# A change to a kernel

A Trainium2 kernel in raw Bass. Each change is traced through the code before it is run; then its result is given, and at the end why.

## The inputs

From the reference program:

~~~python
kernel_name = 'mk_cond_seq_d2_seqx_r4_d7c5d6'
~~~

The reference program's inputs, by name, type and shape:

~~~text
x: float32 [64, 64, 512]
itok_B_17_1546: int32 [64]
itok_B_1_2: int32 [64]
_lenS: int32 [64]
L0_cond_Wq: float32 [512, 512]
L0_cond_Wk: float32 [512, 512]
L0_cond_Wv: float32 [512, 512]
L0_cond_Wp: float32 [512, 512]
L0_cond_bp: float32 [512]
L0_cond_cW1: float32 [512, 2048]
L0_cond_cb1: float32 [2048]
L0_cond_cW2: float32 [2048, 512]
L0_cond_cb2: float32 [512]
L0_cond_mW1: float32 [1024, 2048]
L0_cond_mb1: float32 [2048]
L0_cond_mW2: float32 [2048, 512]
L0_cond_mb2: float32 [512]
L1_cond_W_down: float32 [3, 512, 256]
L1_cond_b_down: float32 [3, 256]
L1_cond_W_up: float32 [3, 256, 512]
L1_cond_b_up: float32 [3, 512]
L1_cond_gamma: float32 [3, 512]
L1_cond_beta: float32 [3, 512]
~~~

## The kernel

This version passes the check below. Parts that the changes do not touch are left out, as marked.

~~~python
from contextlib import ExitStack
import concourse.bass as bass
from concourse import mybir
P = 128
F32 = mybir.dt.float32
F32R = mybir.dt.float32r
I32 = mybir.dt.int32
ALU = mybir.AluOpType
ACT = mybir.ActivationFunctionType
AX_X = mybir.AxisListType.X
B, S, D = 64, 64, 512
H = 4 * D
R, KD = 3, 256
TOK = 512
NT = B * S // TOK
BT = TOK // S
DC = D // P
JH = H // P
NP = TOK // P
SCALE = float(D) ** -0.5
LN_EPS = 1e-5
W1_STAGE, W1_RING, W2_RING = 4, 8, 2
W1_AHEAD = 4
QT, QA, QC, QM = DC, DC, JH, 2 * JH
Q_PRE = QT + QA + QC
Q_ITER = QT + QM + QA + QC
G_PRE = DC + DC + JH
G_ITER = DC + JH + DC + JH
LATE = B - BT
NG = 2 * R
NPAIR = B // 2 + 2 * ((R - 1) // 2)
NSLOT = 2 * NPAIR
UNROLL = 4
LOOPS = (NPAIR - 3) // UNROLL
CB1, MB1, BP, CB2, MB2 = 0, JH, 2 * JH, 2 * JH + DC, 2 * JH + 2 * DC
NBIAS = 2 * JH + 3 * DC
def program(nc, xT, xk, w1c, w1m, w2c, w2m, wqT, wkT, wvT, wp, bias, target, role,
            wd, wu, bd, bu, gamma, beta, out):
    wa_dram = nc.dram_tensor("wa_blocks", (2 * DC, P, D), F32).ap()
    z_dram = nc.dram_tensor("z_by_batch", (B, P, DC * S), F32).ap()
    ctx = ExitStack()
    with ctx:
        def sb(name, shape, dt=F32, on=ctx):
            return on.enter_context(nc.sbuf_tensor(name, shape, dt))
        def sem(name):
            return ctx.enter_context(nc.semaphore(name))
        def f32(ap):
            return ap.bitcast(F32)
        def hl(name, shape, on=ctx):
            return sb(name + "_hi", shape, F32R, on), sb(name + "_lo", shape, F32R, on)
# ... lines 51 to 56 left out
        first_t = sb("first_t", [1, NPAIR], I32)
        second_t = sb("second_t", [1, NPAIR], I32)
        role_t = sb("role_t", [1, NPAIR], I32)
# ... lines 60 to 77 left out
            before = sb("before", [B, B], on=tile0)
# ... lines 79 to 119 left out
        wd_hi, wd_lo = hl("wd", [P, R, DC, KD])
        wu_hi, wu_lo = hl("wu", [P, R, KD // P, D])
        with ExitStack() as staging:
            l1_st = sb("l1_st", [P, R, DC * KD], on=staging)
        z_hi, z_lo = hl("z", [P, 4, DC, P])
        zs = sb("zs", [P, 4, 2, DC, S])
        sb("zt_place", [P, 2, TOK])
        hs = sb("hs", [P, 2, KD])
        ht_hi, ht_lo = hl("ht", [P, 2, KD])
        yn = sb("yn", [P, 2, D])
        yg = sb("yg", [P, 2, D])
        sb("w2_end", [P, D])
        gam = sb("gam", [P, R, D])
        bet = sb("bet", [P, R, D])
        yo = sb("yo", [P, 2, D])
        st6 = sb("st6", [P, 6])
        mv = sb("mv", [P, 2])
        veps = sb("veps", [P, 2])
        negm = sb("negm", [P, 2])
        rstd = sb("rstd", [P, 2])
        nbias = sb("nbias", [P, 2])
        def bank(name):
            return ctx.enter_context(nc.psum_tensor(name, [P, 512], F32))
        hb = [bank("hb0"), bank("hb1")]
        acc = [bank(f"acc{c}") for c in range(DC)]
        sp_bank = bank("scores")
        y_bank = bank("yb")
        def s_parts(bank):
            return bank[:, 0:2 * P].rearrange("p (h n) -> p h n", h=2)
        def pt_part(bank):
            return bank[:, 2 * P:3 * P]
        def y_parts(bank):
            return bank[:].rearrange("p (c h n) -> p c h n", c=2, h=2)
        s_banks0 = [sp_bank, hb[1]]
        y_banks0 = [y_bank, hb[0]]
        d_ps = hb
        ht_ps = [sp_bank, y_bank]
        u_ps = acc
# ... lines 158 to 181 left out
        sort_in, sort_v, sort_mm, sorted_s = sem("roles_loaded"), sem("sort_vector"), sem("sort_mm"), sem("order_ready")
        l1_loaded, l1_hi, l1_lo = [sem("down_loaded"), sem("up_loaded")], sem("adapter_hi"), sem("adapter_lo")
        rows_loaded = sem("bias_rows_loaded")
        row_hi, row_lo, row_in = sem("bias_row_hi"), sem("bias_row_lo"), sem("bias_row_moved")
        gb_loaded, ones_s, mhalf_s = sem("gamma_beta_loaded"), sem("ones_ready"), sem("minus_half")
        zl = [sem(f"z_loaded{k}") for k in range(4)]
        zh_s, zl_s = sem("z_hi_split"), sem("z_lo_split")
        d_mm, gelu_s, ht_mm, ht_hi_s, ht_lo_s = sem("down_mm"), sem("gelu_done"), sem("ht_mm"), sem("ht_hi_ready"), sem("ht_lo_ready")
        u_mm, st_s, mv_s, ve_s = sem("up_mm"), sem("stats"), sem("mean_var"), sem("var_eps")
        rstd_s, nb_s, yn_s, yg_s, yo_s = sem("rstd"), sem("neg_mean_rstd"), sem("normalised"), sem("times_gamma"), sem("row_ready")
        a_stored = [sem("first_stored0"), sem("first_stored1")]
        b_stored = [sem("second_stored0"), sem("second_stored1")]
        zb_rows = zb[:].rearrange("p b c s -> p (b c s)").rearrange("p (k n) -> p k n", k=DC)
        def bcol(col):
            return bias_sb[:, col:col + 1]
        block = ctx.enter_context(nc.Block())
        @block.sync
        def _(sp):
            for k in range(DC):
                sp.dma_start(xr[:, k, :], wqT[:, k, :]).then_inc(qk_loaded[k], 16)
                sp.dma_start(zb_rows[:, k, :], wkT[:, k, :]).then_inc(qk_loaded[k], 16)
            sp.dma_start(x_st[:], xT[0]).then_inc(x0_loaded, 16)
            sp.dma_start(wv_st[:], wvT).then_inc(wv_loaded, 16)
            sp.dma_start(role_i[:], role).then_inc(sort_in, 16)
            sp.dma_start(bias_sb[:], bias).then_inc(const_in, 16)
            sp.dma_start(tgt_i[:], target.to_broadcast([P, B])).then_inc(const_in, 16)
            sp.wait_ge(qw_lo, 2 * DC)
# ... lines 209 to 216 left out
            sp.wait_ge(wa_stored, 32)
            def load_w1(q, k, src, reuse=True):
                if reuse:
                    sp.wait_ge(w1_lo_s, q - (W1_STAGE - 1))
                sp.dma_start(w1_st[:, k % W1_STAGE, :], src).then_inc(w1_loaded[k % W1_STAGE], 16)
            def load_w2(n, k, src, reuse=True):
                if reuse:
                    sp.wait_ge(w2_lo_s, n - (W2_RING - 1))
                sp.dma_start(w2_st[:, k % W2_RING, :], src).then_inc(w2_loaded[k % W2_RING], 16)
            def head(q, n_end, src, w2_last, w2_next):
                for c in range(W1_AHEAD):
                    load_w1(q + c, c, src[c])
                    if w2_last is w2c:
                        load_w2(n_end - 3 + c, JH - 3 + c, w2_last[JH - 3 + c] if c < 3 else w2_next[0])
                    elif c % 2:
                        load_w2(n_end - 1 + c // 2, JH - 1 + c // 2, w2_last[JH - 1] if c == 1 else w2_next[0])
            def body_m(q, n):
                for k in range(W1_AHEAD, QM):
                    load_w1(q + k, k, w1m[k])
                    if k % 2:
                        j = (k - W1_AHEAD) // 2 + 1
                        load_w2(n + j, j, w2m[j])
            def body_c(q, n):
                for k in range(W1_AHEAD, QC):
                    load_w1(q + k, k, w1c[k])
                    load_w2(n + k - 3, k - 3, w2c[k - 3], reuse=not (isinstance(n, int) and k - 3 < W2_RING))
# ... lines 243 to 246 left out
            with sp.Fori(0, NT - 1) as i:
# ... lines 248 to 256 left out
                body_c(q + QT + QM + QA, n + JH)
            q, n = (NT - 1) * Q_ITER + Q_PRE, (NT - 1) * 2 * JH + JH
            head(q, n, w1m, w2c, w2m)
            body_m(q, n)
            load_w2(n + JH - 1, JH - 1, w2m[JH - 1])
            n_end = n + JH
            def load_z(n, slot):
                for k, table in enumerate((first_t, second_t)):
                    b = sp.value_load(table[0:1, bass.ds(n, 1)], min_val=0, max_val=B - 1)
                    sp.dma_start(zs[:, slot, k, :, :].rearrange("p c s -> p (c s)"),
                                 z_dram[bass.ds(b, 1)].rearrange("o p f -> (o p) f")).then_inc(zl[slot], 16)
            def store_second(n, slot):
                b = sp.value_load(second_t[0:1, bass.ds(n, 1)], min_val=0, max_val=B - 1)
                dst = out[bass.ds(b, 1)].rearrange("o s d -> (o s) d")
                sp.wait_ge(yo_s, n + 1)
                sp.wait_ge(a_stored[slot], (n - slot) * 8 + 16)
                sp.dma_start(dst, yo[S:2 * S, slot, :]).then_inc(b_stored[slot], 16)
            sp.wait_ge(sorted_s, 3)
            sp.wait_ge(z_stored, (NT - 1) * 16)
            sp.wait_ge(xr_sum, NT * DC)
            sp.wait_ge(c_lo_s, NT * DC)
            for n in range(4):
                load_z(n, n)
            sp.wait_ge(w1_lo_s, q + QM)
            sp.wait_ge(w2_lo_s, n_end)
            sp.dma_start(gam[:], gamma.to_broadcast([P, R, D])).then_inc(gb_loaded, 16)
            sp.dma_start(bet[:], beta.to_broadcast([P, R, D])).then_inc(gb_loaded, 16)
            for n in range(2):
                sp.wait_ge(zl_s, n + 1)
                load_z(n + 4, n)
            def unit(m, u, load):
                if load:
                    sp.wait_ge(zl_s, m + 3)
                    load_z(m + 6, (u + 2) % 4)
                store_second(m, u % 2)
            sp.wait_ge(z_stored, NT * 16)
            sp_loops = (NPAIR - 6) // UNROLL
            with sp.Fori(0, sp_loops) as k:
                for u in range(UNROLL):
                    unit(k * UNROLL + u, u, True)
            for m in range(sp_loops * UNROLL, NPAIR):
                unit(m, m % 4, m + 6 < NPAIR)
            for s in range(2):
                uses = (NPAIR + 1 - s) // 2
                sp.wait_ge(b_stored[s], 16 * uses)
                sp.wait_ge(a_stored[s], 16 * uses)
        @block.gpsimd
        def _(pool):
            pool.dma_start(rows_f[:, 0:KD], bd).then_inc(rows_loaded, 16)
            pool.dma_start(rows_f[:, KD:KD + D], bu).then_inc(rows_loaded, 16)
            nc.gpsimd.memset(ident[:], 0.0).then_inc(pool_c, 1)
            nc.gpsimd.memset(before[:], 1.0).then_inc(pool_c, 1)
            nc.gpsimd.memset(mhalf[:], -0.5).then_inc(mhalf_s, 1)
            pool.wait_ge(pool_c, 2)
            pool.wait_ge(mhalf_s, 1)
            nc.gpsimd.affine_select(out=ident[:], in_=ident[:], compare_op=ALU.not_equal, fill=1.0,
                                    base=0, pattern=[[-1, P]], channel_multiplier=1).then_inc(pool_c, 1)
            nc.gpsimd.affine_select(out=before[:], in_=before[:], compare_op=ALU.is_gt, fill=0.0,
                                    base=0, pattern=[[1, B]], channel_multiplier=-1).then_inc(pool_c, 1)
            nc.gpsimd.iota(iota_p[:], pattern=[[P, DC]], base=0, channel_multiplier=1,
                           allow_small_or_imprecise_dtypes=True).then_inc(pool_c, 1)
            nc.gpsimd.iota(iota_f[:], pattern=[[1, NSLOT]], base=0, channel_multiplier=0,
                           allow_small_or_imprecise_dtypes=True).then_inc(pool_c, 1)
            nc.gpsimd.iota(even[:], pattern=[[2, B // 2]], base=0, channel_multiplier=0,
                           allow_small_or_imprecise_dtypes=True).then_inc(pool_c, 1)
            def load_xk(t, p):
                pool.dma_start(xk_st[:, p % 2, :], xk[bass.ds(t * NP + p, 1)].rearrange("o p d -> (o p) d")
                               ).then_inc(xk_loaded[p % 2], 16)
# ... lines 325 to 331 left out
            with pool.Fori(0, NT - 1) as i:
# ... lines 333 to 335 left out
                pool.wait_ge(x_lo_s, i * DC + 2 * DC)
                nxt = (i + 2) % NT
                pool.dma_start(x_st[:], xT[bass.ds(nxt, 1)].rearrange("o p c n -> (o p) c n")).then_inc(x_loaded, 16)
                pool.wait_ge(z_ready, i * DC + DC)
                pool.dma_start(z_dram[bass.ds(i * BT, BT)].rearrange("b p f -> p b f"),
                               zb[:].rearrange("p b c s -> p b (c s)")).then_inc(z_stored, 16)
                pool.wait_ge(z_stored, i * 16 + 16)
                pool.dma_start(xr[:], xT[bass.ds(i + 1, 1)].rearrange("o p c n -> (o p) c n")).then_inc(xr_loaded, 16)
            pool.wait_ge(x_lo_s, (NT + 1) * DC)
            pool.dma_start(l1_st[:], wd.rearrange("p r k n -> p r (k n)")).then_inc(l1_loaded[0], 16)
            pool.wait_ge(l1_lo, R)
            pool.dma_start(l1_st[:], wu.rearrange("p r k n -> p r (k n)")).then_inc(l1_loaded[1], 16)
            pool.wait_ge(z_ready, NT * DC)
            pool.dma_start(z_dram[(NT - 1) * BT:NT * BT].rearrange("b p f -> p b f"),
                           zb[:].rearrange("p b c s -> p b (c s)")).then_inc(z_stored, 16)
            def inverse_std(n, slot, reuse):
                pool.wait_ge(ve_s, n + 1)
                if reuse:
                    pool.wait_ge(yn_s, n - 1)
                nc.gpsimd.tensor_tensor(rstd[:, slot:slot + 1], veps[:, slot:slot + 1], mhalf[:],
                                        ALU.pow).then_inc(rstd_s, 1)
                pool.wait_ge(rstd_s, n + 1)
                nc.gpsimd.tensor_tensor(nbias[:, slot:slot + 1], negm[:, slot:slot + 1], rstd[:, slot:slot + 1],
                                        ALU.mult).then_inc(nb_s, 1)
            def store_first(n, slot):
                b = pool.value_load(first_t[0:1, bass.ds(n, 1)], min_val=0, max_val=B - 1)
                dst = out[bass.ds(b, 1)].rearrange("o s d -> (o s) d")
                pool.wait_ge(yo_s, n + 1)
                pool.dma_start(dst, yo[0:S, slot, :]).then_inc(a_stored[slot], 16)
            inverse_std(0, 0, False)
            inverse_std(1, 1, False)
            store_first(0, 0)
            with pool.Fori(0, LOOPS) as k:
                for u in range(UNROLL):
                    inverse_std(k * UNROLL + (2 + u), u % 2, True)
                    store_first(k * UNROLL + (1 + u), (1 + u) % 2)
            for n in range(LOOPS * UNROLL + 2, NPAIR):
                inverse_std(n, n % 2, True)
                store_first(n - 1, (n - 1) % 2)
            store_first(NPAIR - 1, (NPAIR - 1) % 2)
            for s in range(2):
                pool.wait_ge(a_stored[s], 16 * ((NPAIR + 1 - s) // 2))
        @block.scalar
        def _(act):
            for k in range(DC):
                act.wait_ge(qk_loaded[k], 32)
                nc.scalar.copy(t_hi[:, k, :], xr[:, k, :]).then_inc(qw_hi, 1)
                nc.scalar.copy(y_hi[:, k, :], zb_rows[:, k, :]).then_inc(qw_hi, 1)
            def product(m):
                act.wait_ge(wa_mm, m + 1)
                if m == DC:
                    act.wait_ge(w1_lo_s, DC)
                    act.wait_ge(wa_stored, 16)
                k = m % DC
                nc.scalar.copy(w1_st[:, :, k * P:(k + 1) * P],
                               acc[k][:].rearrange("p (j n) -> p j n", j=DC)).then_inc(wa_out, 1)
            def split_w1(q, k):
                if isinstance(q, int) and q < 2 * DC:
                    act.wait_ge(wa_out, DC if q < DC else 2 * DC)
                else:
                    act.wait_ge(w1_loaded[k % W1_STAGE], (q - 2 * DC - k % W1_STAGE) * (16 // W1_STAGE) + 16)
                nc.scalar.copy(w1_hi[:, k % W1_RING, :], w1_st[:, k % W1_STAGE, :]).then_inc(w1_hi_s, 1)
            def split_w2(n, k):
                act.wait_ge(w2_loaded[k % W2_RING], (n - k % W2_RING) * (16 // W2_RING) + 16)
                act.wait_ge(acc_mm, n - 1)
                nc.scalar.copy(w2_hi[:, k % W2_RING, :], w2_st[:, k % W2_RING, :]).then_inc(w2_hi_s, 1)
            def split_x(t, c):
                if isinstance(t, int) and t == 0:
                    act.wait_ge(x0_loaded, 16)
                else:
                    act.wait_ge(x_loaded, t * 16)
                nc.scalar.copy(x_hi[:, c, :], x_st[:, c, :]).then_inc(x_hi_s, 1)
            def softmax(m):
                act.wait_ge(nmx_s, m + 1)
                for k in range(2):
                    r = slice(k * S, (k + 1) * S)
                    ins = nc.scalar.activation(pe_[r, r], s_sb[r, :], ACT.Exp, bias=nmx[r, :], scale=SCALE,
                                               accum_out=rs[r, :])
                ins.then_inc(exp_s, 1)
            def split_xk(m, p):
                act.wait_ge(xk_loaded[p % 2], (m - p % 2) * 8 + 16)
                nc.scalar.copy(xk_hi[:], xk_st[:, p % 2, :]).then_inc(xk_hi_s, 1)
            def split_pt(m, bank):
                act.wait_ge(pt_mm, m + 1)
                nc.scalar.copy(pt_hl[:, 0], pt_part(bank)).then_inc(pt_hi_s, 1)
            def split_y(m, p, h):
                act.wait_ge(y_sum, m * 2 + h + 1)
                nc.scalar.copy(y_hi[:, 2 * h:2 * h + 2, p * P:(p + 1) * P], y_sb[:, 2 * h:2 * h + 2]).then_inc(y_hi_s, 1)
# ... lines 424 to 433 left out
            def stage_a(g, q, pos):
                for c in range(DC):
                    act.wait_ge(h_mm, g + c + 1)
                    nc.scalar.activation(a_hi[:, c, :], hb[c % 2][:], ACT.Identity,
                                         bias=bcol(BP + c)).then_inc(h_hi_s, 1)
                    split_w1(q + c + W1_AHEAD, pos + c + W1_AHEAD)
            def gelu(g, j, col):
                act.wait_ge(h_mm, g + j + 1)
                act.wait_ge(h_lo_s, g + j - 1)
                nc.scalar.activation(h_hi[:, j % 2, :], hb[j % 2][:], ACT.Gelu, bias=bcol(col + j))
                nc.scalar.activation(hf[:, j % 2, :], hb[j % 2][:], ACT.Gelu,
                                     bias=bcol(col + j)).then_inc(h_hi_s, 1)
            def stage_c(g, q, pos, n, x_next):
                for j in range(JH):
                    split_w1(q + j + W1_AHEAD, pos + j + W1_AHEAD)
                    gelu(g, j, CB1)
                    split_w2(n + j + 1, j + 1)
                    if 4 <= j < 4 + DC:
                        split_x(x_next, j - 4)
            def stage_m(g, q, pos, n, pair, last=False):
                for j in range(JH):
                    for k in (2 * j, 2 * j + 1):
# ... lines 456 to 466 left out
            def split_l1(j):
                for load, w, j0 in ((0, wd_hi, 4), (1, wu_hi, 10)):
                    if j0 <= j < j0 + R:
                        act.wait_ge(l1_loaded[load], 16)
                        nc.scalar.copy(w[:, j - j0].rearrange("p k n -> p (k n)"), l1_st[:, j - j0, :]).then_inc(l1_hi, 1)
            def split_z(n, slot):
                if isinstance(n, int) and n < 2:
                    act.wait_ge(l1_lo, 2 * R)
                act.wait_ge(zl[slot], (n - slot) * 8 + 32)
                nc.scalar.copy(z_hi[:, slot].rearrange("p c (k s) -> p c k s", k=2),
                               zs[:, slot].rearrange("p k c s -> p c k s")).then_inc(zh_s, 1)
            def cms_hi(t):
                for c in range(DC):
                    act.wait_ge(cf_s, t * DC + c + 1)
                    nc.scalar.copy(c_hi[:, c, :], cf[:, c, :]).then_inc(c_hi_s, 1)
# ... lines 482 to 526 left out
            with act.Fori(0, NT - 1) as i:
# ... lines 528 to 537 left out
                stage_m(g + DC, q + QT, QT, n, i * NP + NP)
                stage_a(g + DC + JH, q + QT + QM, QT + QM)
                stage_c(g + 2 * DC + JH, q + QT + QM + QA, 0, n + JH, i + 2)
            cms_hi(NT - 1)
            g, q, n = (NT - 1) * G_ITER + G_PRE, (NT - 1) * Q_ITER + Q_PRE, (NT - 1) * 2 * JH + JH
            stage_m(g, q, 0, n, None, last=True)
            def gelu_pair(n, slot):
                act.wait_ge(d_mm, n + 1)
                nc.scalar.activation(hs[:, slot, :], d_ps[slot][:, 0:KD], ACT.Gelu).then_inc(gelu_s, 1)
            def normalise(n, u):
                slot = u % 2
                act.wait_ge(nb_s, n + 1)
                nc.scalar.activation(yn[:, slot, :], u_ps[u % 4][:], ACT.Identity, bias=nbias[:, slot:slot + 1],
                                     scale=rstd[:, slot:slot + 1]).then_inc(yn_s, 1)
            def unit(n, u, z, d, norm):
                act.wait_ge(ht_mm, n + 1)
                nc.scalar.copy(ht_hi[:, u % 2, :], ht_ps[u % 2][:, 0:KD]).then_inc(ht_hi_s, 1)
                if d:
                    gelu_pair(n + 1, (u + 1) % 2)
                if norm:
                    normalise(n - 1, u - 1)
                if z:
                    if norm:
                        act.wait_ge(u_mm, n)
                    split_z(n + 3, (u + 3) % 4)
            gelu_pair(0, 0)
            split_z(2, 2)
            unit(0, 0, True, True, False)
            unit(1, 1, True, True, True)
            with act.Fori(0, LOOPS) as k:
                for u in range(UNROLL):
                    unit(k * UNROLL + (2 + u), 2 + u, True, True, True)
            for n in range(LOOPS * UNROLL + 2, NPAIR):
                unit(n, n % 4, n + 3 < NPAIR, n + 1 < NPAIR, True)
            normalise(NPAIR - 1, NPAIR - 1)
        @block.vector
        def _(dve):
            nc.vector.memset(pe_[:], 0.0).then_inc(zero_p, 1)
            nc.vector.memset(ones[:], 1.0).then_inc(const_s, 1)
            dve.wait_ge(pool_c, 7)
            nc.vector.tensor_copy(ident_r[:], ident[:]).then_inc(const_s, 1)
            def split_projection(n, lo, hi, src):
                dve.wait_ge(qw_hi, n + 1)
                nc.vector.tensor_tensor(lo, src, f32(hi), ALU.subtract).then_inc(qw_lo, 1)
            nc.vector.memset(ones2f[:], 1.0).then_inc(ones_s, 1)
            dve.wait_ge(ones_s, 1)
# ... lines 584 to 587 left out
            def product(k):
                dve.wait_ge(wa_mm, k + 1)
                nc.vector.tensor_copy(w1_st[:, :, k * P:(k + 1) * P],
                                      acc[k][:].rearrange("p (j n) -> p j n", j=DC)).then_inc(wa_out, 1)
            def onehot_bias():
                dve.wait_ge(const_in, 32)
                nc.vector.tensor_copy(tgt_f[:], tgt_i[:]).then_inc(const_s, 1)
                dve.wait_ge(const_s, 3)
                for c in range(DC):
                    nc.vector.tensor_scalar(ohb[:, c, :], tgt_f[:], iota_p[:, c:c + 1], bcol(CB2 + c),
                                            ALU.is_equal, ALU.add).then_inc(ohb_s, 1)
            did = [0]
            def link(ins):
                did[0] += 1
                ins.then_inc(sort_v, 1)
                dve.wait_ge(sort_v, did[0])
# ... lines 604 to 626 left out
            def sort_pairs():
# ... lines 628 to 634 left out
                link(nc.vector.tensor_tensor(pick[:, 2], fill[:, 2], slots[:, 0, :, 1], ALU.add))
                nc.vector.tensor_copy(first_t[:], pick[:, 0]).then_inc(sorted_s, 1)
                nc.vector.tensor_copy(role_t[:], pick[:, 1]).then_inc(sorted_s, 1)
                nc.vector.tensor_copy(second_t[:], pick[:, 2]).then_inc(sorted_s, 1)
            def split_w1(q, k):
                dve.wait_ge(w1_hi_s, q + 1)
                nc.vector.tensor_tensor(w1_lo[:, k % W1_RING, :], w1_st[:, k % W1_STAGE, :],
                                        f32(w1_hi[:, k % W1_RING, :]), ALU.subtract).then_inc(w1_lo_s, 1)
            def split_w2(n, k):
                dve.wait_ge(w2_hi_s, n + 1)
                nc.vector.tensor_tensor(w2_lo[:, k % W2_RING, :], w2_st[:, k % W2_RING, :],
                                        f32(w2_hi[:, k % W2_RING, :]), ALU.subtract).then_inc(w2_lo_s, 1)
            def split_x(t, c):
                dve.wait_ge(x_hi_s, t * DC + c + 1)
                nc.vector.tensor_tensor(x_lo[:, c, :], x_st[:, c, :], f32(x_hi[:, c, :]),
                                        ALU.subtract).then_inc(x_lo_s, 1)
            def row_max(m, bank):
                dve.wait_ge(s_mm, m + 1)
# ... lines 653 to 659 left out
                dve.wait_ge(mx_s, m + 1)
                nc.vector.tensor_scalar(nmx[:], mx[:], -SCALE, None, ALU.mult).then_inc(nmx_s, 1)
            def normalise_p(m):
                dve.wait_ge(exp_s, m + 1)
                nc.vector.reciprocal(rinv[:], rs[:]).then_inc(rinv_s, 1)
                dve.wait_ge(rinv_s, m + 1)
                nc.vector.tensor_scalar(pn[:], pe_[:], rinv[:], None, ALU.mult).then_inc(pn_s, 1)
            def split_xk(m, p):
                dve.wait_ge(xk_hi_s, m + 1)
                nc.vector.tensor_tensor(xk_lo[:], xk_st[:, p % 2, :], f32(xk_hi[:]),
                                        ALU.subtract).then_inc(xk_lo_s, 1)
            def split_pt(m, bank):
                dve.wait_ge(pt_hi_s, m + 1)
                nc.vector.tensor_tensor(pt_hl[:, 1], pt_part(bank), f32(pt_hl[:, 0]), ALU.subtract).then_inc(pt_lo_s, 1)
            def sum_y(m, h, bank):
                dve.wait_ge(y_mm, m * 2 + h + 1)
                nc.vector.reduce_sum(y_sb[:, 2 * h:2 * h + 2], y_parts(bank).rearrange("p c h n -> p c n h"),
                                     AX_X).then_inc(y_sum, 1)
            def split_y(m, p, h):
                dve.wait_ge(y_hi_s, m * 2 + h + 1)
                half = (slice(None), slice(2 * h, 2 * h + 2), slice(p * P, (p + 1) * P))
                nc.vector.tensor_tensor(y_lo[half], y_sb[:, 2 * h:2 * h + 2], f32(y_hi[half]),
                                        ALU.subtract).then_inc(y_lo_s, 1)
            def attention(m, s):
                p = s // 4
# ... lines 685 to 694 left out
            def t_lo_half(g, c):
                dve.wait_ge(h_hi_s, g + c + 1)
                nc.vector.tensor_tensor(t_lo[:, c, :], hb[c % 2][:], f32(t_hi[:, c, :]),
                                        ALU.subtract).then_inc(h_lo_s, 1)
            def stage_a(g, q, pos, between=None):
                for c in range(DC):
                    dve.wait_ge(h_hi_s, g + c + 1)
                    nc.vector.scalar_tensor_tensor(out=a_lo[:, c, :], in0=hb[c % 2][:], scalar=bcol(BP + c),
                                                   in1=f32(a_hi[:, c, :]), op0=ALU.add,
                                                   op1=ALU.subtract).then_inc(h_lo_s, 1)
                    split_w1(q + c + W1_AHEAD, pos + c + W1_AHEAD)
                    if between and c:
# ... lines 707 to 709 left out
            def h_lo_half(g, j):
                dve.wait_ge(h_hi_s, g + j + 1)
                nc.vector.tensor_tensor(h_lo[:, j % 2, :], hf[:, j % 2, :], f32(h_hi[:, j % 2, :]),
                                        ALU.subtract).then_inc(h_lo_s, 1)
            def stage_c(g, q, pos, n, x_next, more={}):
                for j in range(JH):
# ... lines 716 to 720 left out
                    if j in more:
                        more[j]()
            def stage_m(g, q, pos, n, t, pair, last=False):
                for j in range(JH):
                    for k in (2 * j, 2 * j + 1):
# ... lines 726 to 740 left out
            def split_l1(j):
                for w_hi, w_lo, j0, at in ((wd_hi, wd_lo, 4, 0), (wu_hi, wu_lo, 10, R)):
                    if j0 <= j < j0 + R:
                        r = j - j0
                        dve.wait_ge(l1_hi, at + r + 1)
                        nc.vector.tensor_tensor(w_lo[:, r].rearrange("p k n -> p (k n)"), l1_st[:, r, :],
                                                f32(w_hi[:, r]).rearrange("p k n -> p (k n)"),
                                                ALU.subtract).then_inc(l1_lo, 1)
            def split_z(n, slot):
                dve.wait_ge(zh_s, n + 1)
                nc.vector.tensor_tensor(z_lo[:, slot].rearrange("p c (k s) -> p c k s", k=2),
                                        zs[:, slot].rearrange("p k c s -> p c k s"),
                                        f32(z_hi[:, slot]).rearrange("p c (k s) -> p c k s", k=2),
                                        ALU.subtract).then_inc(zl_s, 1)
            def batches(ap):
                return ap.rearrange("p (b s) -> p b s", s=S)
            def cms_f32(t, c, n_end):
                if c == 0:
                    dve.wait_ge(acc_mm, n_end)
                oh = ohb[:, c, bass.ds(t * BT, BT)]
                nc.vector.tensor_tensor(batches(cf[:, c, :]), batches(acc[c][:]),
                                        oh.unsqueeze(2).to_broadcast([P, BT, S]),
                                        ALU.add).then_inc(cf_s, 1)
            def add_x(t, c):
                dve.wait_ge(cf_s, t * DC + c + 1)
                dve.wait_ge(xr_loaded, t * 16 + 16)
                nc.vector.tensor_tensor(xr[:, c, :], xr[:, c, :], cf[:, c, :], ALU.add).then_inc(xr_sum, 1)
            def cms_lo(t, c):
                dve.wait_ge(c_hi_s, t * DC + c + 1)
                nc.vector.tensor_tensor(c_lo[:, c, :], cf[:, c, :], f32(c_hi[:, c, :]),
                                        ALU.subtract).then_inc(c_lo_s, 1)
            def z_chunk(t, c, n_end):
                if c == 0:
                    dve.wait_ge(acc_mm, n_end)
                    dve.wait_ge(xr_sum, t * DC + DC)
                nc.vector.scalar_tensor_tensor(out=zt[:, c % 2, :], in0=acc[c][:], scalar=bcol(MB2 + c),
                                               in1=xr[:, c, :], op0=ALU.add, op1=ALU.add).then_inc(zt_s, 1)
                dve.wait_ge(zt_s, t * DC + c + 1)
                nc.vector.tensor_scalar(zb[:, :, c, :], batches(zt[:, c % 2, :]), 0.0, 1.0,
                                        ALU.max, ALU.min).then_inc(z_ready, 1)
# ... lines 781 to 784 left out
            dve.wait_ge(row_hi, 1)
            nc.vector.tensor_tensor(rows_lo[:], rows_f[:], f32(rows_hi[:]), ALU.subtract).then_inc(row_lo, 1)
            for m in (0, 2):
                product(m)
# ... lines 789 to 816 left out
            with dve.Fori(0, NT - 1) as i:
# ... lines 818 to 837 left out
                qa, ga = q + QT + QM, g + DC + JH
                stage_a(ga, qa, QT + QM, between=lambda c: z_chunk(i, c, n + JH))
                stage_c(ga + DC, qa + QA, 0, n + JH, i + 2)
            g, q, n = (NT - 1) * G_ITER + G_PRE, (NT - 1) * Q_ITER + Q_PRE, (NT - 1) * 2 * JH + JH
            for c in range(DC):
                cms_f32(NT - 1, c, n)
                if c:
                    cms_lo(NT - 1, c - 1)
            cms_lo(NT - 1, DC - 1)
            stage_m(g, q, 0, n, NT - 1, None, last=True)
            n_end = n + JH
            def stats(n, u):
                dve.wait_ge(u_mm, n + 1)
                nc.vector.bn_stats(st6[:], u_ps[u % 4][:]).then_inc(st_s, 1)
            def moments(n, slot):
                nc.vector.bn_aggr(mv[:], st6[:]).then_inc(mv_s, 1)
                dve.wait_ge(mv_s, n + 1)
                nc.vector.tensor_scalar(negm[:, slot:slot + 1], mv[:, 0:1], -1.0, None, ALU.mult)
                nc.vector.tensor_scalar(veps[:, slot:slot + 1], mv[:, 1:2], LN_EPS, None, ALU.add).then_inc(ve_s, 1)
            def scale_shift(n, slot, reuse):
                r = dve.value_load(role_t[0:1, bass.ds(n, 1)], min_val=0, max_val=R - 1)
                if reuse:
                    dve.wait_ge(a_stored[slot], (n - slot) * 8)
                    dve.wait_ge(b_stored[slot], (n - slot) * 8)
                dve.wait_ge(yn_s, n + 1)
                nc.vector.tensor_tensor(yg[:, slot, :], yn[:, slot, :],
                                        gam[:, bass.ds(r, 1), :].rearrange("p o d -> p (o d)"),
                                        ALU.mult).then_inc(yg_s, 1)
                dve.wait_ge(yg_s, n + 1)
                nc.vector.tensor_tensor(yo[:, slot, :], yg[:, slot, :],
                                        bet[:, bass.ds(r, 1), :].rearrange("p o d -> p (o d)"),
                                        ALU.add).then_inc(yo_s, 1)
            def unit(n, u, z, tail, scale, reuse):
                if tail:
                    stats(n - 1, u - 1)
                    dve.wait_ge(st_s, n)
                    if scale:
                        dve.wait_ge(ve_s, n - 1)
                dve.wait_ge(ht_hi_s, n + 1)
                nc.vector.tensor_tensor(ht_lo[:, u % 2, :], ht_ps[u % 2][:, 0:KD], f32(ht_hi[:, u % 2, :]),
                                        ALU.subtract).then_inc(ht_lo_s, 1)
                if tail:
                    moments(n - 1, (u - 1) % 2)
                if z:
                    split_z(n + 2, (u + 2) % 4)
                if scale:
                    scale_shift(n - 2, u % 2, reuse)
            for c in range(2):
                z_chunk(NT - 1, c, n_end)
            unit(0, 0, True, False, False, False)
            z_chunk(NT - 1, 2, n_end)
            unit(1, 1, True, True, False, False)
            z_chunk(NT - 1, 3, n_end)
            dve.wait_ge(gb_loaded, 32)
            unit(2, 2, True, True, True, False)
            unit(3, 3, True, True, True, False)
            dve_loops = (NPAIR - 6) // UNROLL
            with dve.Fori(0, dve_loops) as k:
                for u in range(UNROLL):
                    unit(k * UNROLL + (4 + u), u, True, True, True, True)
            for n in range(dve_loops * UNROLL + 4, NPAIR):
                unit(n, n % 4, n + 2 < NPAIR, True, True, True)
            stats(NPAIR - 1, NPAIR - 1)
            dve.wait_ge(st_s, NPAIR)
            dve.wait_ge(ve_s, NPAIR - 1)
            moments(NPAIR - 1, (NPAIR - 1) % 2)
            for n in (NPAIR - 2, NPAIR - 1):
                scale_shift(n, n % 2, True)
        @block.tensor
        def _(pe):
            def mm3(ps, w, x, first, last):
                nc.tensor.matmul(ps, w[0], x[0], start=first, stop=False)
                nc.tensor.matmul(ps, w[0], x[1], start=False, stop=False)
                return nc.tensor.matmul(ps, w[1], x[0], start=False, stop=last)
            def chunk(pair, k, cols):
                return [half[:, k, cols] for half in pair]
            ALL = slice(0, TOK)
            def w1_block(k, c):
                cols = slice(c * P, (c + 1) * P)
                return w1_hi[:, k % W1_RING, cols], w1_lo[:, k % W1_RING, cols]
            def product_rows(m, k, lhs, rhs):
                rows = slice(m * P, (m + 1) * P)
                ins = mm3(acc[m][:], chunk(lhs, k, rows), chunk(rhs, k, ALL), k == 0, k == DC - 1)
                if k == DC - 1:
                    ins.then_inc(wa_mm, 1)
            def product2(m):
                if m == 0:
                    pe.wait_ge(wa_out, DC)
                for k in range(DC):
                    if m == 0:
                        pe.wait_ge(qw_lo, 2 * DC + 2 * k + 2)
                    product_rows(m, k, (a_hi, a_lo), (c_hi, c_lo))
            def sort_counts():
                pe.wait_ge(sort_v, 8)
                nc.tensor.matmul(y_bank[0:B, 0:NG], before[:], onehot[:], start=True, stop=True).then_inc(sort_mm, 1)
                nc.tensor.matmul(y_bank[0:B, NG:2 * NG], ones[:], onehot[:], start=True, stop=True).then_inc(sort_mm, 1)
            def sort_gather():
                pe.wait_ge(sort_v, 8 + 2 * NG + 1 + (NG - 1) + 4)
                for v in range(3):
                    ins = nc.tensor.matmul(y_bank[0:1, 64 + v * NSLOT:64 + (v + 1) * NSLOT], batch_f[:, v:v + 1],
                                           slot1[:], start=True, stop=True)
                ins.then_inc(sort_mm, 1)
            def project(g, c, w, x, first=None):
                if first is not None:
                    pe.wait_ge(w1_lo_s, first)
                else:
                    pe.wait_ge(h_lo_s, g + c - 1)
                for k in range(DC):
                    ins = mm3(hb[c % 2][:], w1_block(w + c, k), chunk(x, k, ALL), k == 0, k == DC - 1)
                ins.then_inc(h_mm, 1)
            def half_step(pos, bank, kq, x, first, last, ready=None):
                for k in range(DC):
                    if ready is not None and k in (0, DC - 1):
                        pe.wait_ge(h_lo_s, ready - (k == 0))
                    ins = mm3(hb[bank][:], w1_block(pos + kq, k), chunk(x, k, ALL), first and k == 0, last and k == DC - 1)
                if last:
                    ins.then_inc(h_mm, 1)
# ... lines 955 to 975 left out
            def turn_p(m, bank):
                pe.wait_ge(pn_s, m + 1)
                nc.tensor.transpose(pt_part(bank), pn[:], ident[:]).then_inc(pt_mm, 1)
# ... lines 979 to 1004 left out
            def stage_c(g, free, more={}):
                for j in range(JH):
                    half_step(0, j % 2, j, (a_hi, a_lo), True, True, g if j == 0 else None)
                    if j:
                        second_layer(g + j, j - 1, free if j == 1 else None)
                    if j in more:
                        more[j]()
# ... lines 1012 to 1076 left out
            def pair_role(n):
                return pe.value_load(role_t[0:1, bass.ds(n, 1)], min_val=0, max_val=R - 1)
            def rows(ap, r):
                return ap[:, bass.ds(r, 1)].rearrange("p o n -> p (o n)")
# ... lines 1081 to 1089 left out
            def turn(n, u):
                r = pair_role(n)
                pe.wait_ge(gelu_s, n + 1)
                for k in range(KD // P):
                    ins = nc.tensor.transpose(ht_ps[u % 2][:, k * P:(k + 1) * P], hs[:, u % 2, k * P:(k + 1) * P],
                                              ident[:])
                ins.then_inc(ht_mm, 1)
                ps = u_ps[u % 4]
                if isinstance(n, int) and n < 4:
                    pe.wait_ge(zt_s, (NT - 1) * DC + n + 1)
                else:
                    pe.wait_ge(yn_s, n - 3)
                nc.tensor.matmul(ps[:], ones2[:], rows(brow[:, :, KD:KD + D], r), start=True, stop=False)
                for k in range(DC):
                    for z in (z_hi, z_lo):
                        nc.tensor.matmul(ps[:, k * P:(k + 1) * P], z[:, u % 4, k, :], ident_r[:], start=False,
                                         stop=False)
                return r
            def up(n, u, r):
                pe.wait_ge(ht_lo_s, n + 1)
                for k in range(KD // P):
                    w = [rows(half[:, :, k, :], r) for half in (wu_hi, wu_lo)]
                    cols = slice(k * P, (k + 1) * P)
                    ins = mm3(u_ps[u % 4][:], (ht_hi[:, u % 2, cols], ht_lo[:, u % 2, cols]), w, False,
                              k == KD // P - 1)
                ins.then_inc(u_mm, 1)
            def unit(n, u, d):
                r = turn(n, u)
                if d:
                    down(n + 1, u + 1)
                up(n, u, r)
# ... lines 1121 to 1129 left out
def kernel(**inputs):
# ... lines 1131 to 1134 left out
    def rows(w):
        return w.reshape(-1, P, w.shape[-1]).transpose(1, 0, 2)
    def blocks(w):
        k, n = w.shape
        return w.reshape(k // D, DC, P, n // P, P).transpose(3, 0, 2, 1, 4).reshape(-1, P, D)
# ... lines 1140 to 1163 left out
    args = [nc.dram_tensor(n, v.shape, mybir.dt.from_np(v.dtype), kind="ExternalInput").ap() for n, v in arrays.items()]
    out = nc.dram_tensor("out", (B, S, D), F32, kind="ExternalOutput").ap()
# ... lines 1166 to 1169 left out
~~~

## The check

Each version is built for the chip and then run in the instruction-level simulator with its race detector on. The run must end, and the outputs must be finite and agree with the reference within bounds. A version can fail by a data race, a semaphore race, a deadlock, NaN or inf, wrong values, a read of memory that it has not written, or a refusal by the build. The simulator fills memory that was never written with NaN and refuses most reads of bytes that still belong to an earlier tile. The race detector takes semaphore waits and drains, with what follows from them, as order. Queue order serves between TensorE's matmuls and transposes, except in the row-tile case below; on another engine it does not order a compute instruction's write after an earlier compute instruction's read, whatever the distance. It also counts as data races, when nothing orders them, two engines on one PSUM bank and 32-partition quadrant, reads included; two matmuls from different row tiles of one tiling mode into one bank and quadrant; and two Pool instructions in which different Q7 cores both read or both write the same 16 partitions, the cores being counted from each operand's start partition. A wait on an engine's compute instruction covers its earlier compute instructions. Most reads of SBUF or PSUM bytes last written under another tensor's name are refused, padding included.

## Change 1, to the kernel above

~~~diff
--- before.py
+++ after.py
@@ -126,18 +126,15 @@
         sb("zt_place", [P, 2, TOK])
         hs = sb("hs", [P, 2, KD])
         ht_hi, ht_lo = hl("ht", [P, 2, KD])
-        yn = sb("yn", [P, 2, D])
         yg = sb("yg", [P, 2, D])
-        sb("w2_end", [P, D])
+        sb("w2_end", [P, 3 * D])
         gam = sb("gam", [P, R, D])
         bet = sb("bet", [P, R, D])
-        yo = sb("yo", [P, 2, D])
+        yo = sb("yo", [P, UNROLL, D])
         st6 = sb("st6", [P, 6])
-        mv = sb("mv", [P, 2])
+        mv = sb("mv", [P, 2, 2])
         veps = sb("veps", [P, 2])
-        negm = sb("negm", [P, 2])
         rstd = sb("rstd", [P, 2])
-        nbias = sb("nbias", [P, 2])
         def bank(name):
             return ctx.enter_context(nc.psum_tensor(name, [P, 512], F32))
         hb = [bank("hb0"), bank("hb1")]
@@ -188,9 +185,9 @@
         zh_s, zl_s = sem("z_hi_split"), sem("z_lo_split")
         d_mm, gelu_s, ht_mm, ht_hi_s, ht_lo_s = sem("down_mm"), sem("gelu_done"), sem("ht_mm"), sem("ht_hi_ready"), sem("ht_lo_ready")
         u_mm, st_s, mv_s, ve_s = sem("up_mm"), sem("stats"), sem("mean_var"), sem("var_eps")
-        rstd_s, nb_s, yn_s, yg_s, yo_s = sem("rstd"), sem("neg_mean_rstd"), sem("normalised"), sem("times_gamma"), sem("row_ready")
-        a_stored = [sem("first_stored0"), sem("first_stored1")]
-        b_stored = [sem("second_stored0"), sem("second_stored1")]
+        rstd_s, yg_s, yo_s = sem("rstd"), sem("times_gamma"), sem("row_ready")
+        a_stored = [sem(f"first_stored{k}") for k in range(2)]
+        b_stored = [sem(f"second_stored{k}") for k in range(UNROLL)]
         zb_rows = zb[:].rearrange("p b c s -> p (b c s)").rearrange("p (k n) -> p k n", k=DC)
         def bcol(col):
             return bias_sb[:, col:col + 1]
@@ -265,12 +262,17 @@
                     b = sp.value_load(table[0:1, bass.ds(n, 1)], min_val=0, max_val=B - 1)
                     sp.dma_start(zs[:, slot, k, :, :].rearrange("p c s -> p (c s)"),
                                  z_dram[bass.ds(b, 1)].rearrange("o p f -> (o p) f")).then_inc(zl[slot], 16)
-            def store_second(n, slot):
-                b = sp.value_load(second_t[0:1, bass.ds(n, 1)], min_val=0, max_val=B - 1)
-                dst = out[bass.ds(b, 1)].rearrange("o s d -> (o s) d")
+            def rows_of(table, n):
+                b = sp.value_load(table[0:1, bass.ds(n, 1)], min_val=0, max_val=B - 1)
+                return out[bass.ds(b, 1)].rearrange("o s d -> (o s) d")
+            def store_first(n, u):
+                dst = rows_of(first_t, n)
                 sp.wait_ge(yo_s, n + 1)
-                sp.wait_ge(a_stored[slot], (n - slot) * 8 + 16)
-                sp.dma_start(dst, yo[S:2 * S, slot, :]).then_inc(b_stored[slot], 16)
+                sp.dma_start(dst, yo[0:S, u % UNROLL, :]).then_inc(a_stored[u % 2], 16)
+            def store_second(n, u):
+                dst = rows_of(second_t, n)
+                sp.wait_ge(a_stored[u % 2], (n - u % 2) * 8 + 16)
+                sp.dma_start(dst, yo[S:2 * S, u % UNROLL, :]).then_inc(b_stored[u % UNROLL], 16)
             sp.wait_ge(sorted_s, 3)
             sp.wait_ge(z_stored, (NT - 1) * 16)
             sp.wait_ge(xr_sum, NT * DC)
@@ -288,18 +290,22 @@
                 if load:
                     sp.wait_ge(zl_s, m + 3)
                     load_z(m + 6, (u + 2) % 4)
-                store_second(m, u % 2)
+                store_first(m, u)
+                if not isinstance(m, int) or m:
+                    store_second(m - 1, u + UNROLL - 1)
             sp.wait_ge(z_stored, NT * 16)
-            sp_loops = (NPAIR - 6) // UNROLL
+            unit(0, 0, True)
+            sp_loops = (NPAIR - 7) // UNROLL
             with sp.Fori(0, sp_loops) as k:
                 for u in range(UNROLL):
-                    unit(k * UNROLL + u, u, True)
-            for m in range(sp_loops * UNROLL, NPAIR):
-                unit(m, m % 4, m + 6 < NPAIR)
-            for s in range(2):
-                uses = (NPAIR + 1 - s) // 2
-                sp.wait_ge(b_stored[s], 16 * uses)
-                sp.wait_ge(a_stored[s], 16 * uses)
+                    unit(k * UNROLL + (u + 1), u + 1, True)
+            for m in range(sp_loops * UNROLL + 1, NPAIR):
+                unit(m, m, m + 6 < NPAIR)
+            store_second(NPAIR - 1, NPAIR - 1)
+            for u in range(UNROLL):
+                sp.wait_ge(b_stored[u], 16 * ((NPAIR - 1 - u) // UNROLL + 1))
+            for u in range(2):
+                sp.wait_ge(a_stored[u], 16 * ((NPAIR - 1 - u) // 2 + 1))
         @block.gpsimd
         def _(pool):
             pool.dma_start(rows_f[:, 0:KD], bd).then_inc(rows_loaded, 16)
@@ -348,33 +354,13 @@
             pool.wait_ge(z_ready, NT * DC)
             pool.dma_start(z_dram[(NT - 1) * BT:NT * BT].rearrange("b p f -> p b f"),
                            zb[:].rearrange("p b c s -> p b (c s)")).then_inc(z_stored, 16)
-            def inverse_std(n, slot, reuse):
+            def inverse_std(n, slot):
                 pool.wait_ge(ve_s, n + 1)
-                if reuse:
-                    pool.wait_ge(yn_s, n - 1)
                 nc.gpsimd.tensor_tensor(rstd[:, slot:slot + 1], veps[:, slot:slot + 1], mhalf[:],
                                         ALU.pow).then_inc(rstd_s, 1)
-                pool.wait_ge(rstd_s, n + 1)
-                nc.gpsimd.tensor_tensor(nbias[:, slot:slot + 1], negm[:, slot:slot + 1], rstd[:, slot:slot + 1],
-                                        ALU.mult).then_inc(nb_s, 1)
-            def store_first(n, slot):
-                b = pool.value_load(first_t[0:1, bass.ds(n, 1)], min_val=0, max_val=B - 1)
-                dst = out[bass.ds(b, 1)].rearrange("o s d -> (o s) d")
-                pool.wait_ge(yo_s, n + 1)
-                pool.dma_start(dst, yo[0:S, slot, :]).then_inc(a_stored[slot], 16)
-            inverse_std(0, 0, False)
-            inverse_std(1, 1, False)
-            store_first(0, 0)
-            with pool.Fori(0, LOOPS) as k:
-                for u in range(UNROLL):
-                    inverse_std(k * UNROLL + (2 + u), u % 2, True)
-                    store_first(k * UNROLL + (1 + u), (1 + u) % 2)
-            for n in range(LOOPS * UNROLL + 2, NPAIR):
-                inverse_std(n, n % 2, True)
-                store_first(n - 1, (n - 1) % 2)
-            store_first(NPAIR - 1, (NPAIR - 1) % 2)
-            for s in range(2):
-                pool.wait_ge(a_stored[s], 16 * ((NPAIR + 1 - s) // 2))
+            with pool.Fori(0, NPAIR // 2) as k:
+                for u in range(2):
+                    inverse_std(k * 2 + u, u)
         @block.scalar
         def _(act):
             for k in range(DC):
@@ -544,20 +530,13 @@
             def gelu_pair(n, slot):
                 act.wait_ge(d_mm, n + 1)
                 nc.scalar.activation(hs[:, slot, :], d_ps[slot][:, 0:KD], ACT.Gelu).then_inc(gelu_s, 1)
-            def normalise(n, u):
-                slot = u % 2
-                act.wait_ge(nb_s, n + 1)
-                nc.scalar.activation(yn[:, slot, :], u_ps[u % 4][:], ACT.Identity, bias=nbias[:, slot:slot + 1],
-                                     scale=rstd[:, slot:slot + 1]).then_inc(yn_s, 1)
-            def unit(n, u, z, d, norm):
+            def unit(n, u, z, d, after):
                 act.wait_ge(ht_mm, n + 1)
                 nc.scalar.copy(ht_hi[:, u % 2, :], ht_ps[u % 2][:, 0:KD]).then_inc(ht_hi_s, 1)
                 if d:
                     gelu_pair(n + 1, (u + 1) % 2)
-                if norm:
-                    normalise(n - 1, u - 1)
                 if z:
-                    if norm:
+                    if after:
                         act.wait_ge(u_mm, n)
                     split_z(n + 3, (u + 3) % 4)
             gelu_pair(0, 0)
@@ -569,7 +548,6 @@
                     unit(k * UNROLL + (2 + u), 2 + u, True, True, True)
             for n in range(LOOPS * UNROLL + 2, NPAIR):
                 unit(n, n % 4, n + 3 < NPAIR, n + 1 < NPAIR, True)
-            normalise(NPAIR - 1, NPAIR - 1)
         @block.vector
         def _(dve):
             nc.vector.memset(pe_[:], 0.0).then_inc(zero_p, 1)
@@ -850,59 +828,57 @@
                 dve.wait_ge(u_mm, n + 1)
                 nc.vector.bn_stats(st6[:], u_ps[u % 4][:]).then_inc(st_s, 1)
             def moments(n, slot):
-                nc.vector.bn_aggr(mv[:], st6[:]).then_inc(mv_s, 1)
+                nc.vector.bn_aggr(mv[:, slot], st6[:]).then_inc(mv_s, 1)
                 dve.wait_ge(mv_s, n + 1)
-                nc.vector.tensor_scalar(negm[:, slot:slot + 1], mv[:, 0:1], -1.0, None, ALU.mult)
-                nc.vector.tensor_scalar(veps[:, slot:slot + 1], mv[:, 1:2], LN_EPS, None, ALU.add).then_inc(ve_s, 1)
-            def scale_shift(n, slot, reuse):
-                r = dve.value_load(role_t[0:1, bass.ds(n, 1)], min_val=0, max_val=R - 1)
+                nc.vector.tensor_scalar(veps[:, slot:slot + 1], mv[:, slot, 1:2], LN_EPS, None, ALU.add).then_inc(ve_s, 1)
+            def of_role(table, r):
+                return table[:, bass.ds(r, 1), :].rearrange("p o d -> p (o d)")
+            def centre(n, u, r):
+                nc.vector.scalar_tensor_tensor(out=yg[:, u % 2, :], in0=u_ps[u % 4][:], scalar=mv[:, u % 2, 0:1],
+                                               in1=of_role(gam, r), op0=ALU.subtract, op1=ALU.mult).then_inc(yg_s, 1)
+            def scale_shift(n, u, r, reuse):
                 if reuse:
-                    dve.wait_ge(a_stored[slot], (n - slot) * 8)
-                    dve.wait_ge(b_stored[slot], (n - slot) * 8)
-                dve.wait_ge(yn_s, n + 1)
-                nc.vector.tensor_tensor(yg[:, slot, :], yn[:, slot, :],
-                                        gam[:, bass.ds(r, 1), :].rearrange("p o d -> p (o d)"),
-                                        ALU.mult).then_inc(yg_s, 1)
+                    dve.wait_ge(b_stored[u % 4], (n - u % 4) * (16 // UNROLL))
                 dve.wait_ge(yg_s, n + 1)
-                nc.vector.tensor_tensor(yo[:, slot, :], yg[:, slot, :],
-                                        bet[:, bass.ds(r, 1), :].rearrange("p o d -> p (o d)"),
-                                        ALU.add).then_inc(yo_s, 1)
-            def unit(n, u, z, tail, scale, reuse):
+                dve.wait_ge(rstd_s, n + 1)
+                nc.vector.scalar_tensor_tensor(out=yo[:, u % 4, :], in0=yg[:, u % 2, :], scalar=rstd[:, u % 2:u % 2 + 1],
+                                               in1=of_role(bet, r), op0=ALU.mult, op1=ALU.add).then_inc(yo_s, 1)
+            def unit(n, u, z, tail, reuse):
                 if tail:
+                    r = dve.value_load(role_t[0:1, bass.ds(n - 1, 1)], min_val=0, max_val=R - 1)
                     stats(n - 1, u - 1)
                     dve.wait_ge(st_s, n)
-                    if scale:
-                        dve.wait_ge(ve_s, n - 1)
                 dve.wait_ge(ht_hi_s, n + 1)
                 nc.vector.tensor_tensor(ht_lo[:, u % 2, :], ht_ps[u % 2][:, 0:KD], f32(ht_hi[:, u % 2, :]),
                                         ALU.subtract).then_inc(ht_lo_s, 1)
                 if tail:
                     moments(n - 1, (u - 1) % 2)
+                    centre(n - 1, u - 1, r)
                 if z:
                     split_z(n + 2, (u + 2) % 4)
-                if scale:
-                    scale_shift(n - 2, u % 2, reuse)
+                if tail:
+                    scale_shift(n - 1, u - 1, r, reuse)
             for c in range(2):
                 z_chunk(NT - 1, c, n_end)
-            unit(0, 0, True, False, False, False)
-            z_chunk(NT - 1, 2, n_end)
-            unit(1, 1, True, True, False, False)
-            z_chunk(NT - 1, 3, n_end)
+            unit(0, 0, True, False, False)
+            for c in range(2, DC):
+                z_chunk(NT - 1, c, n_end)
             dve.wait_ge(gb_loaded, 32)
-            unit(2, 2, True, True, True, False)
-            unit(3, 3, True, True, True, False)
-            dve_loops = (NPAIR - 6) // UNROLL
+            for n in range(1, 5):
+                unit(n, n, True, True, False)
+            dve_loops = (NPAIR - 7) // UNROLL
             with dve.Fori(0, dve_loops) as k:
                 for u in range(UNROLL):
-                    unit(k * UNROLL + (4 + u), u, True, True, True, True)
-            for n in range(dve_loops * UNROLL + 4, NPAIR):
-                unit(n, n % 4, n + 2 < NPAIR, True, True, True)
-            stats(NPAIR - 1, NPAIR - 1)
+                    unit(k * UNROLL + (5 + u), 5 + u, True, True, True)
+            for n in range(dve_loops * UNROLL + 5, NPAIR):
+                unit(n, n, n + 2 < NPAIR, True, True)
+            last = NPAIR - 1
+            r = dve.value_load(role_t[0:1, last:last + 1], min_val=0, max_val=R - 1)
+            stats(last, last)
             dve.wait_ge(st_s, NPAIR)
-            dve.wait_ge(ve_s, NPAIR - 1)
-            moments(NPAIR - 1, (NPAIR - 1) % 2)
-            for n in (NPAIR - 2, NPAIR - 1):
-                scale_shift(n, n % 2, True)
+            moments(last, last % 2)
+            centre(last, last, r)
+            scale_shift(last, last, r, True)
         @block.tensor
         def _(pe):
             def mm3(ps, w, x, first, last):
@@ -1098,7 +1074,7 @@
                 if isinstance(n, int) and n < 4:
                     pe.wait_ge(zt_s, (NT - 1) * DC + n + 1)
                 else:
-                    pe.wait_ge(yn_s, n - 3)
+                    pe.wait_ge(yg_s, n - 3)
                 nc.tensor.matmul(ps[:], ones2[:], rows(brow[:, :, KD:KD + D], r), start=True, stop=False)
                 for k in range(DC):
                     for z in (z_hi, z_lo):
~~~

### Trace

1. Hunks in order, with R = 3, B = 64, NPAIR = 34, UNROLL = 4, LOOPS = 7.
 - SBUF: `yn`, `negm`, `nbias` go; `w2_end` grows from D to 3D; `yo` goes from 2 to 4 slots; `mv` becomes [P, 2, 2].
 - Semaphores: `nb_s`, `yn_s` go; `b_stored` goes from 2 to 4.
 - SP: `store_first` moves here; `store_second(m - 1)` follows `store_first(m)`; the loop is peeled; end waits are rewritten.
 - Pool: only `pow` into `rstd` remains, in 17 trips of 2.
 - ACT: `normalise` goes.
 - DVE: `centre` reads `u_ps`, `mv`, `gam` and writes `yg`; `scale_shift` reads `yg`, `rstd`, `bet` and writes `yo`, now for n-1; units are renumbered.
 - PE: `turn` waits on `yg_s` instead of `yn_s`.

2. Layout. Before, `yn` (4096 bytes), `yg` (4096) and `w2_end` (2048) preceded `gam`. Now `yg` (4096) and `w2_end` (6144) do: 10240 bytes both ways, so `gam`, `bet` and the start of `yo` stay put. `yo` adds 4096 bytes, `mv` adds 8, and the two removed columns give back 16. Later small tensors move up about 4 KiB. The SBUF total cannot be formed, because most allocations are left out.

3. Does `yg` at the old `yn` bytes collide with a late reader? Its first write is `centre(0)` in DVE unit 1, after `dve.wait_ge(u_mm, n + 1)` with value 1, `st_s` 1 and `ht_hi_s` 2. These cover all earlier PE matmuls, earlier DVE instructions and ACT through its unit 1. The old `yn` write was not ordered against z chunk 3 or the last `zb` store, so neither lies there. For `yo` slots 2 and 3 and `st6`, what earlier tensors lay beneath is in left-out lines; the same waits precede the writes of the `yo` slots, and of these waits `u_mm` with value 1 precedes that of `st6`.

4. SP trips. `sp_loops = (34 - 7) // 4` = 6: unit 0, then 1..24, then 25..33. Loop trip k=0, u=3 is unit(4, 4): load 10 into slot (4+2)%4 = 2, correct; `store_first` uses yo slot 0 and `a_stored[0]`; `store_second(3, 7)` uses slot 3, `a_stored[1]`, `b_stored[3]`, correct. Loads end at m = 27, pair 33. `store_second(33)` closes the run.

5. Can `a_stored` be met by different increments? `store_second(m)` waits (m - m%2)*8 + 16: m=0 gives 16, m=1 gives 16, m=2 gives 32, m=33 gives 272 = 17*16. It is issued after `store_first(m + 1)`, which has the other parity, and before `store_first(m + 2)`. Store m-2 was waited for before store m was issued. So every threshold needs all increments issued so far. This also orders the first and second stores of a pair to one batch.

6. `b_stored[s]` and reuse of `yo`. `scale_shift(n)` waits (n - n%4)*4: n=4 gives 16 on slot 0, n=32 gives 128. That is exactly all stores through n-4. The first half needs no own wait, since SP waited for `a_stored` before issuing the second. Units 1..4 pass reuse False for n = 0..3, and unit 5 handles n=4 with reuse. End waits: counts 9, 9, 8, 8 for `b_stored`, and 17, 17 for `a_stored`; all equal the issued stores.

7. Could duplicated batches in different pairs now collide in `out`? The order between stores of pairs up to three apart is looser than before. How empty pairs are filled is in the left-out part of `sort_pairs`, so no fault follows from printed lines.

8. DVE trips. `dve_loops` = 6: units 0, 1..4, 5..28, 29..33, then the last tail for 33. Loop u arguments 5..8 give u-1 of 4..7 against n-1 = 4, 5, 6, 7, so modulo 2 and 4 agree. The last z split is n = 31, giving 33.

9. Removed `ve_s` wait: does `st6` or `mv` now race? `bn_aggr` is followed by `dve.wait_ge(mv_s, n + 1)`, so the next `bn_stats` cannot overtake its read. `mv[:, slot]` is rewritten by n+2; `scale_shift(n)` already waited `yg_s` n+1, which covers both `centre(n)` and the earlier `veps(n)`. Both reads of the old slot are closed.

10. `yg` write after read: `centre(n+2)` against `scale_shift(n)`. The `stats` of the next unit increments `st_s`, and `dve.wait_ge(st_s, n)` covers the earlier `scale_shift`. The read after write is closed by `yg_s`. The final tail keeps `dve.wait_ge(st_s, NPAIR)`.

11. Pool against DVE. `veps` slot at n+2: DVE waited `rstd_s` n+1 in `scale_shift(n)`, so Pool has read it. `rstd` slot at n+2: Pool waits `ve_s` n+3, and that `veps` instruction comes after `scale_shift(n)` on DVE, so its completion covers the read. The removed `yn_s` wait is thus replaced. 17*2 = 34 calls match.

12. PE against `u_ps`. `turn(n)`, n >= 4, waits `yg_s` n-3, which is `centre(n-4)`, the last reader of bank n%4, and it covers `bn_stats(n-4)`. For n < 4 the `zt_s` wait stays. ACT no longer touches these banks, so no pairing of two engines on one bank remains unordered.

13. Did ACT lose order with `normalise`? `ht_hi` is overwritten after `ht_mm` n+1, which follows `up(n-1)` in PE order. `hs` is overwritten after `d_mm` n+2, behind `turn(n-1)`. The z slot is still guarded by `act.wait_ge(u_mm, n)` under `after`, with the same arguments.

14. Deadlock? DVE now waits `gb_loaded` before unit 1. SP issues those loads after `w1_lo_s`, `w2_lo_s`, `xr_sum`, all before this phase. Z chunks 2 and 3 need nothing from unit 1, so `z_stored` NT*16 arrives. `store_first(m)` needs yo m, produced in DVE unit m+1, which needs z split m+3; SP has issued load m+6 by then. `scale_shift(4)` needs second store 0, issued after yo 1. PE `turn(4)` needs `centre(0)`, in DVE unit 1, needing only `turn(1)`. No cycle.

15. Operands. `centre` has one PSUM tensor, one SBUF tensor and an SBUF [P, 1] scalar, so it keeps the PSUM page's limit in the Trainium skill of one PSUM tensor input per VectorE instruction. All operands start at partition 0, so the quadrant hang does not arise. The algebra (u - mean)*gamma*rstd + beta equals the earlier one. SP performs more `value_load` calls in its unrolled tail; whether registers suffice, the Trainium skill does not say.

16. Weighing. No printed line leads to a failure. The riskiest new access is the `yo` slot overwrite while stores read it, closed by `dve.wait_ge(b_stored[u % 4], ...)` together with SP's `a_stored` wait. What remains open is space, register count and the hidden overlays. The forecast is a pass.

Verdict before the run: it passes the check (chance of passing: 82 in 100).

### Result

The version passed the check.

## Why change 1 passed

A near version failed with a data race:

~~~text
RaceCondition: Single-core race (core 0)
WRITE(out) without proper synchronization with prior op WRITE(out) that updates rows_stored1 to 112, but this WRITE only waited on rows_stored1 >= 96. Both are SDMA packets (numbered per (queue, engine) ring, over the whole run, in the order their producers registered them): prior is packets on HWDGE queue of SP (qSPDynamicHW) engines 0,1,2,3,4,5,6,7,8,9,10,11,12,13,14,15 (#786 on engine 0); current is packets on HWDGE queue of SP (qSPDynamicHW) engines 0,1,2,3,4,5,6,7,8,9,10,11,12,13,14,15 (#787 on engine 0): same ring (engine 0), but no packet from #786 up to (not including) #787 carries DMB [cut]
[cut]
~~~

From that version to this one (the hunks that bear on the fault; one other is left out):

~~~diff
--- before.py
+++ after.py
@@ -187,5 +187,6 @@
         u_mm, st_s, mv_s, ve_s = sem("up_mm"), sem("stats"), sem("mean_var"), sem("var_eps")
         rstd_s, yg_s, yo_s = sem("rstd"), sem("times_gamma"), sem("row_ready")
-        stored = [sem(f"rows_stored{k}") for k in range(UNROLL)]
+        a_stored = [sem(f"first_stored{k}") for k in range(2)]
+        b_stored = [sem(f"second_stored{k}") for k in range(UNROLL)]
         zb_rows = zb[:].rearrange("p b c s -> p (b c s)").rearrange("p (k n) -> p k n", k=DC)
         def bcol(col):
@@ -262,12 +263,15 @@
                     sp.dma_start(zs[:, slot, k, :, :].rearrange("p c s -> p (c s)"),
                                  z_dram[bass.ds(b, 1)].rearrange("o p f -> (o p) f")).then_inc(zl[slot], 16)
-            def store(n, slot):
-                dst = []
-                for table in (first_t, second_t):
-                    b = sp.value_load(table[0:1, bass.ds(n, 1)], min_val=0, max_val=B - 1)
-                    dst.append(out[bass.ds(b, 1)].rearrange("o s d -> (o s) d"))
+            def rows_of(table, n):
+                b = sp.value_load(table[0:1, bass.ds(n, 1)], min_val=0, max_val=B - 1)
+                return out[bass.ds(b, 1)].rearrange("o s d -> (o s) d")
+            def store_first(n, u):
+                dst = rows_of(first_t, n)
                 sp.wait_ge(yo_s, n + 1)
-                for k in range(2):
-                    sp.dma_start(dst[k], yo[k * S:(k + 1) * S, slot, :]).then_inc(stored[slot], 16)
+                sp.dma_start(dst, yo[0:S, u % UNROLL, :]).then_inc(a_stored[u % 2], 16)
+            def store_second(n, u):
+                dst = rows_of(second_t, n)
+                sp.wait_ge(a_stored[u % 2], (n - u % 2) * 8 + 16)
+                sp.dma_start(dst, yo[S:2 * S, u % UNROLL, :]).then_inc(b_stored[u % UNROLL], 16)
             sp.wait_ge(sorted_s, 3)
             sp.wait_ge(z_stored, (NT - 1) * 16)
@@ -829,5 +839,5 @@
             def scale_shift(n, u, r, reuse):
                 if reuse:
-                    dve.wait_ge(stored[u % 4], (n - u % 4) * (32 // UNROLL))
+                    dve.wait_ge(b_stored[u % 4], (n - u % 4) * (16 // UNROLL))
                 dve.wait_ge(yg_s, n + 1)
                 dve.wait_ge(rstd_s, n + 1)
~~~

The easiest place to break was the two stores of one pair to `out`. `NSLOT` is 68 for 64 batches, so some batch numbers must fill two slots. The filling lines of `sort_pairs` are left out, but the near run shows two stores meeting in `out`.

That version issued both halves back to back in `for k in range(2):`, both incrementing `stored[slot]`. The message gives 96 waited for and 112 from the prior write. On slot 1 the pairs are 1, 5, 9 and 13. Three pairs give 3 * 32 = 96, which is what `scale_shift` waited for at n = 13. The next 16 is pair 13's first store. That loop issues nothing between its two stores, so packets #786 and #787 are pair 13's first and second store, to one batch.

Here `store_second` has `sp.wait_ge(a_stored[u % 2], (n - u % 2) * 8 + 16)`. At n = 13 that is 112, all seven first stores of odd parity, so the first write has landed. The DVE reuse wait moves to `b_stored`, whose store is issued only after that wait.

The rule is in the message, and the Trainium skill's DMA page agrees: one queue or engine does not order two DMA writes of the same bytes; the full completion count does. A chip run of this version is not run.

The trace in hindsight. Step 5 decided it: its thresholds are right, and it says the wait "also orders the first and second stores of a pair to one batch", the near version's fault. Step 16 ranked `yo` reuse as riskiest instead; its closing line holds.

Step 7 is too broad in "pairs up to three apart is looser": one apart nothing changed; only a pair's second store lost order, against the first stores two or three pairs later.

Step 3 is false in saying that the old `yn` write "was not ordered against z chunk 3": `normalise(0)` waited for `nb_s`, which Pool raised only after `pool.wait_ge(z_ready, NT * DC)`. Only the last `zb` store was unordered. No harm follows, since z chunk 3 now precedes `centre(0)` on DVE, behind the `st_s` wait. Its "ACT through its unit 1" also reaches too far: `ht_hi_s` 2 comes from the first copy of that unit.

Step 14 is false in "needing only `turn(1)`": `centre(0)` also follows `dve.wait_ge(gb_loaded, 32)`, which the same step lets complete.

The pass settles, for this input in the simulator, the doubts on space, registers, overlays beneath `yg` and `yo`, and stores of different pairs. Steps 3 and 7 rested partly on left-out lines.

To carry over. When two DMA stores that may name the same DRAM rows are moved onto one queue, check for a wait on the first store's full completion count before the second is issued.
